# A change to a kernel

A Trainium2 kernel in raw Bass. Each change is traced through the code before it is run; then its result is given, and at the end why.

## The inputs

The reference program's inputs, by name, type and shape:

~~~text
x: float32 [4, 512, 128]
ctx_1024: float32 [4, 77, 128]
mask_SxS_bc0: bool [512, 512]
mask_BxS2_if0: int32 [4, 77]
L0_xattn_Wq: float32 [128, 128]
L0_xattn_Wk: float32 [128, 128]
L0_xattn_Wv: float32 [128, 128]
L0_xattn_hist_W: float32 [128, 256]
L0_xattn_hist_b: float32 [256]
L0_xattn_hist_ln_g: float32 [256]
L0_xattn_hist_ln_b: float32 [256]
L0_xattn_ctx_W1: float32 [256, 64]
L0_xattn_ctx_b1: float32 [64]
L0_xattn_ctx_W2: float32 [64, 1]
L0_xattn_ctx_b2: float32 [1]
L0_xattn_kg_W1: float32 [256, 128]
L0_xattn_kg_b1: float32 [128]
L0_xattn_kg_ln_g: float32 [128]
L0_xattn_kg_ln_b: float32 [128]
L0_xattn_kg_W2: float32 [128, 144]
L0_xattn_kg_b2: float32 [144]
L0_xattn_proj_W: float32 [128, 128]
L0_xattn_proj_b: float32 [128]
L0_ffn_Wfc_s: float32 [128, 512]
L0_ffn_bfc_s: float32 [512]
L0_ffn_Wproj_s: float32 [512, 128]
L0_ffn_bproj_s: float32 [128]
L0_ffn_Wr: float32 [128, 8]
L0_ffn_Wfc: float32 [8, 128, 512]
L0_ffn_bfc: float32 [8, 512]
L0_ffn_Wproj: float32 [8, 512, 128]
L0_ffn_bproj: float32 [8, 128]
L1_xattn_Wk: float32 [128, 128]
L1_xattn_bk: float32 [128]
L1_xattn_Wv: float32 [128, 128]
L1_xattn_bv: float32 [128]
L1_xattn_Wq: float32 [128, 128]
L1_xattn_bq: float32 [128]
L1_xattn_Woff: float32 [80, 128]
L1_xattn_boff: float32 [80]
L1_xattn_Wo: float32 [128, 128]
L1_xattn_bo: float32 [128]
L1_ffn_gate_w: float32 [8, 128]
L1_ffn_expert_bias: float32 [8]
L1_ffn_w1: float32 [8, 128, 352]
L1_ffn_w2: float32 [8, 352, 128]
L1_ffn_w3: float32 [8, 128, 352]
L2_xattn_wq: float32 [128, 128]
L2_xattn_wk: float32 [128, 128]
L2_xattn_wv: float32 [128, 128]
L2_xattn_wo: float32 [128, 128]
L2_ffn_W1: float32 [8, 128, 512]
L2_ffn_b1: float32 [8, 512]
L2_ffn_W2: float32 [8, 512, 128]
L2_ffn_b2: float32 [8, 128]
L2_ffn_Wr: float32 [128, 8]
L2_ffn_br: float32 [8]
L3_xattn_W_qkv: float32 [128, 384]
L3_xattn_W_proj: float32 [128, 128]
L3_xattn_b_proj: float32 [128]
L3_ffn_w_q: float32 [128, 1024]
L3_ffn_keys: float32 [8, 32, 2, 64]
L3_ffn_w_down: float32 [8192, 128]
L3_ffn_w_up: float32 [8192, 128]
~~~

## The kernel

This version passes the check below. Parts that the changes do not touch are left out, as marked.

~~~python
from contextlib import ExitStack
import numpy as np
from collections import namedtuple
import concourse.bass as bass
from concourse import mybir
ALU = mybir.AluOpType
ACT = mybir.ActivationFunctionType
F32 = mybir.dt.float32
F32R = mybir.dt.float32r
BF16 = mybir.dt.bfloat16
U32 = mybir.dt.uint32
I32 = mybir.dt.int32
U8 = mybir.dt.uint8
AX_X = mybir.AxisListType.X
P = 128
B, T, D = 4, 512, 128
NT = T // P
S2 = 77
H, HD = 16, 8
EPS = 1e-5
SCALE = HD ** -0.5
NK = 5
E = 8
# ... lines 24 to 26 left out
R = 103
RT = -(-T // R)
RI = R + 2
# ... lines 30 to 32 left out
NTT = B * NT
# ... lines 34 to 39 left out
TRASH = NBLK * BLK
# ... lines 41 to 49 left out
    def link(self, ins):
        self.n += 1
        ins.then_inc(self.sem, 1)
        self.eng.wait_ge(self.sem, self.n)
def build(nc, A, out, stop_after=99):
    with ExitStack() as ctx:
# ... lines 56 to 61 left out
        ps = ctx.enter_context(nc.psum_tensor("ps", [P, 8, 512], F32))
        ident = sb("ident", [P, P])
        shift = sb("shift", [P, 3, P])
# ... lines 65 to 101 left out
        row_of = sb("row_of", [P, 1]); in_range = sb("in_range", [P, 2])
# ... lines 103 to 106 left out
        hot = sb("hot", [P, 2, NTT, E]); picked = sb("picked", [P, 2, NTT, E])
# ... lines 108 to 121 left out
        def carve(*shape, rows=P, dt=F32):
            n = int(np.prod(shape))
            v = arena[0:rows, at[0]:at[0] + n]
            at[0] += n
            assert at[0] <= ARENA, at[0]
            if dt is not F32:
                v = v.bitcast(dt)
            names = "abcd"[:len(shape)]
            if len(shape) > 1:
                v = v.rearrange(f"p ({' '.join(names)}) -> p {' '.join(names)}",
                                **{n_: s for n_, s in zip(names, shape)})
            return v
# ... lines 134 to 197 left out
        with nc.Block() as block:
            @block.sync
            def _(sp):
# ... lines 201 to 224 left out
                for t in range(RT):
                    lo, hi = max(0, R * t - 1), min(T, R * t + R + 1)
# ... lines 227 to 258 left out
            def p_consts(ch):
                def select(out_, op, fill, base, pattern, mult):
                    ch.link(nc.gpsimd.affine_select(out=out_, in_=out_, compare_op=op, fill=fill, base=base,
                                                    pattern=pattern, channel_multiplier=mult))
# ... lines 263 to 274 left out
                nc.gpsimd.affine_select(out=tri, in_=tri, compare_op=ALU.is_gt, fill=0.0, base=0,
                                        pattern=[[-P, NT], [1, T]], channel_multiplier=-1).then_inc(p_far, 1)
            @block.gpsimd
            def _(pool):
# ... lines 279 to 295 left out
                ch.link(nc.gpsimd.affine_select(out=ident[:, :], in_=ident[:, :], compare_op=ALU.not_equal,
                                                fill=1.0, base=0, pattern=[[-1, P]], channel_multiplier=1))
                ch.link(nc.gpsimd.memset(shift[:, :, :], 0.0))
                ch.link(nc.gpsimd.affine_select(out=shift[:, :, :], in_=shift[:, :, :], compare_op=ALU.not_equal,
                                                fill=1.0, base=0, pattern=[[-1, 3], [-1, P]], channel_multiplier=1))
                ch.link(nc.gpsimd.memset(headmask[:, :], 1.0))
                ch.link(nc.gpsimd.affine_select(out=headmask[:, :], in_=headmask[:, :], compare_op=ALU.is_ge,
                                                fill=0.0, base=0, pattern=[[-HD, H]], channel_multiplier=1))
                ch.link(nc.gpsimd.affine_select(out=headmask[:, :], in_=headmask[:, :], compare_op=ALU.is_ge,
                                                fill=0.0, base=HD - 1, pattern=[[HD, H]], channel_multiplier=-1))
                ch.link(nc.gpsimd.memset(sel4, 0.0))
                ch.link(nc.gpsimd.affine_select(out=sel4, in_=sel4, compare_op=ALU.not_equal,
                                                fill=1.0, base=0, pattern=[[-1, B], [0, P]], channel_multiplier=1))
# ... lines 309 to 311 left out
                ch.link(nc.gpsimd.affine_select(out=in_range[:, 0:1], in_=in_range[:, 0:1], compare_op=ALU.not_equal, fill=0.0, base=0,
                                                pattern=[[0, 1]], channel_multiplier=1))
                ch.link(nc.gpsimd.affine_select(out=in_range[:, 1:2], in_=in_range[:, 1:2], compare_op=ALU.not_equal, fill=0.0, base=-S2,
                                                pattern=[[0, 1]], channel_multiplier=1))
# ... lines 316 to 321 left out
                ch.link(nc.gpsimd.affine_select(out=before_bf[:, :], in_=before_bf[:, :], compare_op=ALU.is_gt, fill=0.0, base=0,
                                                pattern=[[1, P]], channel_multiplier=-1))
# ... lines 324 to 331 left out
                ch.link(nc.gpsimd.affine_select(out=upto[:, :, :], in_=upto[:, :, :], compare_op=ALU.is_ge, fill=0.0, base=0,
                                                pattern=[[1, E], [-1, E]], channel_multiplier=0))
# ... lines 334 to 401 left out
            def _(dve):
# ... lines 403 to 433 left out
                nc.vector.tensor_scalar(awt, ps[0:B, 6, 0:S2], sm[:, 0:1], None, ALU.subtract).then_inc(p_dve, 1)
# ... lines 435 to 497 left out
            def _(act):
# ... lines 499 to 505 left out
                nc.scalar.copy(awc, ps[0:S2, 6, 128:128 + B]).then_inc(p_act, 1)
                act.wait_ge(p_pe, 7)
                nc.scalar.copy(ccT, ps[:, 7, 0:2 * B].rearrange("p (c b) -> p c b", c=2)).then_inc(p_act, 1)
# ... lines 509 to 511 left out
                nc.scalar.copy(khT, ps[:, 1, 0:B]).then_inc(p_act, 1)
# ... lines 513 to 521 left out
        HG = 4
# ... lines 523 to 549 left out
        xT0 = [x[:, :, :].rearrange("p t d -> p (t d)"), xn[:, :, :].rearrange("p t d -> p (t d)"), xnT, zrow[:, 0:T]]
        rows_in = [sem(f"rows_in{i}") for i in range(4)]; scattered = [sem(f"scattered{b}") for b in range(B)]; landed = [sem(f"landed{i}") for i in range(2)]
        q0_mm = lsem("q0_mm")
        m = {n: sem("m_" + n) for n in ("diff", "ediff", "bmap", "T", "xT", "w", "up", "act", "gated", "down", "y", "sup", "sact", "sdown", "sadd",
# ... lines 554 to 560 stand in the diff
                                        "kcr", "s", "exp", "sel", "pv", "pvout", "e", "ee", "num",
                                        "zero", "wide", "kv", "kT", "v", "kS", "kbd", "clean")}
        turn7 = sem("turn7"); free7_act = sem("free7_act"); free7_dve = sem("free7_dve")
        attn_sems = list(c.values()) + [turn7, free7_act, free7_dve, pool_chain, dve_chain]
# ... lines 565 to 569 left out
        low_d = nc.dram_tensor("low_d", (B, 2, H * NK, 2 * P), BF16, kind="Internal").ap()
        causal = nc.values_load(is_causal[0:1, 0:1], min_val=0, max_val=1)
        xa = x_all[:, :, :, :].rearrange("p b t d -> p (b t) d")
        def routing(n, rows, twins, turned_to, place, bank, emptied, finished, reuse):
# ... lines 574 to 586 left out
            def normed(dve, b):
# ... lines 588 to 595 left out
                for t in range(NT):
                    nc.vector.tensor_scalar(rows[b][:, t, 0:D], xa[:, NT * b + t, :], mv16[:, NT * b + t, 0:1],
                                            rstd16[:, NT * b + t:NT * b + t + 1], ALU.subtract, ALU.mult).then_inc(r["xn"], 1)
# ... lines 599 to 604 left out
            def turned(act, arrived, b):
                src = arrived("rt", b)
                reuse(act, b)
                nc.scalar.copy(turned_to(b), src).then_inc(free7_act, 1)
                if not gated:
                    nc.scalar.copy(twins[b][:, :, 0:D], rows[b][:, :, 0:D]).then_inc(r["scaled"], 1)
            def logits(pe, take, b):
                k_ = take("lg", b)
                pe.wait_ge(free7_act, emptied(place["rt", b])[0])
# ... lines 614 to 616 left out
            def take_logits(dve, ch, arrived, b):
                g = glog[:, tiles(b), :]
                lg = arrived("lg", b)[:, 0:NT * E].rearrange("p (t e) -> p t e", t=NT)
                if n == 2:
                    nc.vector.tensor_tensor(g, lg, gb[:, 1:2, :].to_broadcast([P, NT, E]), ALU.add).then_inc(free7_dve, 1)
                else:
                    nc.vector.tensor_copy(g, lg).then_inc(free7_dve, 1)
                dve.wait_ge(free7_dve, emptied(place["lg", b])[1])
                if gated:
                    ch.link(nc.vector.tensor_reduce(gs[:, tiles(b)], g, AX_X, ALU.max))
                    nc.vector.tensor_tensor(g, g, gs[:, tiles(b)].unsqueeze(2).to_broadcast([P, NT, E]), ALU.subtract).then_inc(r["max"], 1)
# ... lines 628 to 630 left out
            def pick(dve, ch, b):
                ts = tiles(b)
                chosen = glog
                if gated:
                    chosen = gsel
# ... lines 636 to 641 left out
                for t in range(NT * b, NT * b + NT):
                    nc.vector.max(gtop[:, t, :], chosen[:, t, :]).then_inc(dve_chain, 1)
                    ch.n += 1
                dve.wait_ge(dve_chain, ch.n)
                for t in range(NT * b, NT * b + NT):
                    nc.vector.max_index(gidx[:, t, :], gtop[:, t, :], chosen[:, t, :]).then_inc(dve_chain, 1)
# ... lines 648 to 650 left out
                for j in range(2):
                    nc.vector.tensor_tensor(hot[:, j, ts, :], iota_e[:, :].unsqueeze(1).to_broadcast([P, NT, E]),
                                            gidf[:, ts, j:j + 1].to_broadcast([P, NT, E]), ALU.is_equal).then_inc(dve_chain, 1)
                    ch.n += 1
                dve.wait_ge(dve_chain, ch.n)
                nc.vector.tensor_tensor(hot_bf[:, ts, :], hot[:, 0, ts, :], hot[:, 1, ts, :], ALU.add).then_inc(r["hot"], 1)
# ... lines 657 to 665 left out
            def places(pe, take, b):
                k_ = take("pl", b)
                pe.wait_ge(r["hot"], b + 1)
                count = NT + (b == B - 1)
                pl = ps[:, k_, 0:count * E].rearrange("p (t e) -> p t e", e=E)
                nc.tensor.matmul(pl, before_bf[:, :], hot_bf[:, NT * b:NT * b + count, :], start=True, stop=False)
                ahead_of = range(NT * b + count - 1)
                for t in ahead_of:
                    lo = max(t + 1 - NT * b, 0)
# ... lines 675 to 677 left out
            def slots(dve, ch, arrived, b):
# ... lines 679 to 684 left out
                dve.wait_ge(free7_dve, emptied(place["pl", b])[1])
# ... lines 686 to 691 left out
        def scatter(pool, n, b, rows, twins, lo=0, hi=NT):
# ... lines 693 to 718 left out
        def shared_hidden(act, q):
            if q:
                act.wait_ge(m["sdown"], q)
            for c in range(4):
                act.wait_ge(m["sup"], 4 * q + c + 1)
                nc.scalar.activation(hs[:, c, :], bnk(1 + c), ACT.Gelu_apprx_tanh, bias=b1_0[:, 0, c:c + 1]).then_inc(m["sact"], 1)
        def moe(n):
# ... lines 726 to 751 left out
            def summands(sp, b):
                if b >= 2:
                    sp.wait_ge(m["added"], b - 1)
                for j in range(2):
                    lo = TRASH + NTT * P * j + T * b
# ... lines 757 to 867 left out
            def combine(dve, ch, b):
                dve.wait_ge(m[f"ys{b % 2}"], 32 * (b // 2 + 1))
                for j in range(2):
                    if gated:
                        ins = nc.vector.tensor_tensor(x_all[:, b, :, :], x_all[:, b, :, :], yg[b % 2][j], ALU.add)
                    else:
                        for t in range(NT):
                            ins = nc.vector.scalar_tensor_tensor(x_all[:, b, t, :], yg[b % 2][j][:, t, :], gval[:, j, NT * b + t:NT * b + t + 1],
# ... lines 876 to 930 left out
            def scalar(act, ahead_of_blocks):
# ... lines 932 to 944 left out
                for i in range(NBLK):
                    if i >= 2:
                        act.wait_ge(m["down"], i - 1)
                    for c, (lo, w) in enumerate(chunks):
# ... lines 949 to 951 left out
                        else:
                            nc.scalar.activation(hT[:, i % 2, c, :], ps[:, 1 + i % 2 * 2 + c // 2, c % 2 * BLK:c % 2 * BLK + BLK], act_fn,
                                                 bias=b1s[:, i % 3, c:c + 1]).then_inc(m["act"], 1)
# ... lines 955 to 962 left out
            def emptied(i):
                d = sum(key[0] in ("lg", "pl") for key in uses[:i + 1])
                return i + 1 - d, d
# ... lines 966 to 978 left out
                    def arrived(*key):
                        dve.wait_ge(turn7, place[key] + 1)
                        return bnk(bank[key])
# ... lines 982 to 989 left out
                    def take(*key):
                        a_, d_ = emptied(max(place[key] - 2, -1))
                        if a_:
                            pe.wait_ge(free7_act, a_)
                        if d_:
                            pe.wait_ge(free7_dve, d_)
                        return bank[key]
# ... lines 997 to 1005 left out
                    def arrived(*key):
                        act.wait_ge(turn7, place[key] + 1)
                        return bnk(bank[key])
# ... lines 1009 to 1045 left out
        def first_causal():
# ... lines 1047 to 1063 left out
            def plan(*key):
                early = key[0] == "n" and key[1] == 0
                uses.append((key, 2 + (3 * key[2] + key[3]) % 4 if early else 7))
# ... lines 1067 to 1103 left out
            def emptied(i):
                d = sum(key[0] in by_dve for key, _ in uses[:i + 1])
                return i + 1 - d, d
# ... lines 1107 to 1120 left out
            with nc.Block() as block:
                @block.gpsimd
                def _(pool):
# ... lines 1124 to 1148 left out
                    def select(n):
                        pool.wait_ge(c["exp"], exps_after(n))
                        for kt, _ in ROUNDS[n % 3]:
                            w = min(T - P * kt, P + 2)
                            v = pt[:, :, COL[kt]:COL[kt] + w]
                            ins = nc.gpsimd.affine_select(out=v, in_=v, compare_op=ALU.is_ge, fill=0.0, base=-2,
# ... lines 1155 to 1188 left out
                    def take(*key):
                        a_, d_ = before(key)
                        if a_:
                            pe.wait_ge(free7_act, a_)
                        if d_:
                            pe.wait_ge(free7_dve, d_)
                        return bank7[key]
# ... lines 1196 to 1356 left out
                    def arrived(*key):
                        act.wait_ge(turn7, place7[key] + 1)
                        return bank7[key]
# ... lines 1360 to 1393 left out
                    def exps(G, rd):
                        n = 3 * G + rd
                        act.wait_ge(c["s"], n + 1)
                        if G:
                            act.wait_ge(c["pv"], n - 2)
                        o, w, heads = ((0, 512, 2), (512, 512, 2), (1024, 256, 4))[rd]
                        for r in range(0, 4, heads):
                            nc.scalar.activation(pt[:, r:r + heads, o:o + w], ps[:, 2 + r:2 + r + heads, 0:w], ACT.Exp, scale=SCALE)\
                                .then_inc(c["exp"], 1)
# ... lines 1403 to 1463 left out
                    def arrived(*key):
                        dve.wait_ge(turn7, place7[key] + 1)
                        return bnk(7)
# ... lines 1467 to 1797 left out
        def product_keys(place, emptied, finished):
# ... lines 1799 to 1855 left out
            def add(dve, ch, t):
                dve.wait_ge(k["act"], acted(t))
                ch.link(nc.vector.tensor_tensor(hv[:, t % 4, :], act_h[:, t % 4, :], esc[:, t % 8, :], ALU.mult))
                for h in range(PKH):
                    ins = nc.vector.scalar_tensor_tensor(xa[:, t, :], rows_g[t % 4][:, h, D:2 * D], hv[:, t % 4, h:h + 1], xa[:, t, :],
# ... lines 1861 to 1892 left out
        def cross_attention(i, blocks):
# ... lines 1894 to 1910 left out
            def plan(*key):
                uses.append((key, 7 if len(uses) % 2 == 0 else 1))
# ... lines 1913 to 1956 left out
            def emptied(n):
                v = sum(key[0] in by_dve for key, _ in uses[:n + 1])
                return n + 1 - v, v
# ... lines 1960 to 2038 left out
                def take(*key):
                    a_, d_ = before(key)
                    if a_:
                        pe.wait_ge(free7_act, a_)
                    if d_:
                        pe.wait_ge(free7_dve, d_)
                    return bank[key]
# ... lines 2046 to 2187 left out
            def ahead_scalar(act):
# ... lines 2189 to 2193 left out
                for gg in range(4):
                    act.wait_ge(c["kv"], 3 + gg)
                    k_ = (3, 4, 5, 0)[gg]
                    nc.scalar.activation(kS[:, gg, :, :], ps[:, k_, 0:B * S2].rearrange("p (b s) -> p b s", b=B), ACT.Identity,
                                         bias=row8[:, :]).then_inc(c["kS"], 1)
            def scalar(act):
                def arrived(*key):
                    act.wait_ge(turn7, place[key] + 1)
                    return bnk(bank[key])
# ... lines 2203 to 2213 left out
                def exps(G, rd):
                    n = 2 * G + rd
                    act.wait_ge(c["s"], G + 1)
                    if n >= 3:
                        act.wait_ge(c["pv"], (n - 3) // 2 + 1)
                    nc.scalar.activation(pt[:, n % 3, :, :], ps[0:S2, 2 + rd * 2:4 + rd * 2, :], ACT.Exp, scale=SCALE)\
                        .then_inc(c["exp"], 1)
# ... lines 2221 to 2280 left out
            def vector(dve, ch):
                def arrived(*key):
                    dve.wait_ge(turn7, place[key] + 1)
                    return bnk(bank[key])
# ... lines 2285 to 2292 left out
                def normed(b):
                    dve.wait_ge(c["mean"], NT * (b + 1))
                    dve.wait_ge(c["rstd"], b + 1)
                    if b:
                        dve.wait_ge(turn7, place["ln", b - 1] + 1)
                    for t in range(NT):
                        nc.vector.tensor_scalar(xn0[:, t, :], x_all[:, b, t, :], mean[:, b % 2, t, 0:1], rst[:, b % 2, t:t + 1],
                                                ALU.subtract, ALU.mult).then_inc(c["xn"], 1)
# ... lines 2301 to 2412 left out
        def sampled_attention(blocks):
            w = wa[0]
            POINTS = HG * NK
            HALF = 2 * P
            at[0] = 0
            ring = [carve(POINTS * HALF // 2, rows=S2 + 1).bitcast(BF16).rearrange("j (r n) -> j r n", r=POINTS) for _ in range(4)]
            start_of = carve(NT, H * NK)
            raw = carve(NT, H * NK); share = carve(2, NT, H * NK, 2)
            pa = carve(NT, H * NK); pb_ = carve(NT, H * NK); pi = carve(NT, H * NK, dt=I32)
            low_rows = carve(T // 2, rows=H * NK).bitcast(BF16)
# ... lines 2423 to 2428 stand in the diff
            NG_ = NT * POINTS * 2 * HD
            gk = [flat1[:, i * NG_:i * NG_ + NG_] for i in range(2)]
            gv = [flat2[:, i * NG_:i * NG_ + NG_] for i in range(2)]
            table = [(flat1, flat2)[b // 2][0:S2 + 1, 2 * NG_ + b % 2 * 768:2 * NG_ + b % 2 * 768 + 768].bitcast(BF16)
                     .rearrange("j (s h c) -> j s h c", s=3, h=H) for b in range(B)]
            q_rows = [wide_rows[:, lo:lo + T].rearrange("p (g t e) -> p g t e", g=4, t=NT) for lo in (0, T, T + NT * RW)]
# ... lines 2435 to 2437 left out
            low = zrow[:, 0:2 * NT * H * NK].rearrange("p (i t r) -> p i t r", i=2, t=NT)
            raw_table = ws2[0:S2 + 1, :, :].rearrange("j c d -> j (c d)")
            bias_table = kern[0:S2 + 1, :, :].rearrange("j b n -> j (b n)")[:, 0:T]
            ctx_pad = wqkv0[:, 0:B * (S2 + 2)].rearrange("p (b j) -> p b j", b=B)
            keys_of = lambda v: v.rearrange("j (h c) -> j h c", h=H)[:, :, 0:2 * HD].rearrange("j h (s e) -> j h s e", s=2)
            values_of = lambda v: v.rearrange("j (h c) -> j h c", h=H)[:, :, 2 * HD:4 * HD].rearrange("j h (e s) -> j h s e", s=2)
# ... lines 2444 to 2460 stand in the diff
                if b >= 2:
                    plan("lg", b - 2)
                if b + 2 < B:
# ... lines 2464 to 2469 stand in the diff
                    plan("y", b - 1)
                if b + 1 < B:
                    plan("low", b + 1)
                if b >= 2:
                    plan("pl", b - 2)
                if b + 2 < B:
                    plan("qt", b + 2); plan("off", b + 2)
                if b:
                    plan("rt", b - 1)
            plan("lg", 2)
            plan("o", 3); plan("y", 3); plan("pl", 2)
            plan("rt", 3); plan("lg", 3); plan("pl", 3)
            by_dve = ("off", "y", "lg", "pl")
            place = {key: n for n, (key, _) in enumerate(uses)}
            bank = dict(uses)
            def emptied(n):
                v = sum(key[0] in by_dve for key, _ in uses[:n + 1])
                return n + 1 - v, v
# ... lines 2488 to 2494 left out
            def reuse(act, b):
                if b:
                    act.wait_ge(turn7, place["lg", b - 1] + 1)
# ... lines 2498 to 2510 left out
            def positions(eng, ch, b):
# ... lines 2512 to 2523 left out
                eng.scalar_tensor_tensor(dx, o3, 0.5, j0, ALU.mult, ALU.subtract).then_inc(s1["fix"], 1)
                eng.wait_ge(s1["fix"], b + 1)
                ch.link(eng.tensor_scalar(share[:, b % 2, :, :, 0], dx, -1.0, 1.0, ALU.mult, ALU.add))
            def sync(sp):
                for b in range(B):
                    for g in range(4):
                        if g == 0:
                            sp.wait_ge(free7_act, emptied(place["low", b])[0])
                            sp.dma_start(low_d[b].rearrange("f r n -> r f n"), low_rows.rearrange("r (f n) -> r f n", f=2))\
                                .then_inc(s1["kept"], 16)
                            sp.wait_ge(s1["kept"], 16 * (b + 1))
                        if (b, g) == (0, 2):
                            blocks.last_rows(sp)
                        for f in range(2):
                            m_ = 2 * (4 * b + g) + f
                            if m_ >= 4:
                                sp.wait_ge(s1["pv"], 2 * m_ - 6)
                            sp.dma_start(ring[m_ % 4].rearrange("j r n -> j (r n)"),
                                         low_d[b, f, POINTS * g:POINTS * g + POINTS, :].rearrange("(a r) n -> a (r n)", a=1)
                                         .to_broadcast([S2 + 1, POINTS * HALF])).then_inc(s1[f"in{m_ % 4}"], 16)
            def gpsimd(pool, ch):
# ... lines 2545 to 2552 left out
                def table_step(b, s):
                    if s == 0:
                        pool.wait_ge(free7_act, emptied(place["kv", b])[0])
                        nc.gpsimd.tensor_tensor(raw_table, raw_table, bias_table, ALU.add).then_inc(s1["rest"], 1)
                    else:
                        pool.wait_ge(s1["tab"], 3 * b + s)
                        nc.gpsimd.tensor_tensor(raw_table, raw_table, table[b][:, s - 1, :, :].rearrange("j h c -> j (h c)"),
                                                ALU.subtract).then_inc(s1["rest"], 1)
                blocks.settled(pool)
                ch.link(nc.gpsimd.memset(ctx_pad, 0.0))
                nc.gpsimd.tensor_copy(ctx_pad[:, :, 1:S2 + 1], ctxT[:, :, :]).then_inc(s1["pad"], 1)
                nc.gpsimd.tensor_tensor(start_of, boff1[:, :].unsqueeze(1).to_broadcast([P, NT, H * NK]),
# ... lines 2565 to 2570 stand in the diff
                    ch.link(ins)
                for s in range(3):
                    table_step(0, s)
                rstd_of(1)
# ... lines 2575 to 2577 left out
                for n in range(N_UNITS):
# ... lines 2579 to 2592 left out
            def tensor(pe):
                def take(*key):
                    a_, d_ = before(key)
                    if a_:
                        pe.wait_ge(free7_act, a_)
                    if d_:
                        pe.wait_ge(free7_dve, d_)
                    return bank[key]
# ... lines 2601 to 2607 left out
                def normed(b):
                    k7 = take("ln", b)
# ... lines 2610 to 2613 left out
                def queries(b):
                    k7 = take("q", b)
                    pe.wait_ge(free7_act, emptied(place["ln", b])[0])
                    nc.tensor.matmul(bnk(k7), w["q"][:, :], xnT, start=True, stop=True).then_inc(turn7, 1)
                def query_rows(b):
                    k7 = take("qt", b)
# ... lines 2620 to 2623 left out
                def offsets(b):
                    k7 = take("off", b)
                    pe.wait_ge(free7_act, emptied(place["q", b])[0])
                    for t in range(NT):
# ... lines 2628 to 2633 stand in the diff
                    for t in range(NT):
                        mm = nc.tensor.transpose(ps[0:H * NK, k7, t * P:t * P + P], low[:, b % 2, t, :], ident[:, :])
# ... lines 2636 to 2643 stand in the diff
                        pe.wait_ge(s1["out"], i - 2)
                    for h in range(HG):
                        for p_ in range(NK):
                            col = (h % 2 * NK + p_) * 4 * HD
                            for s in range(3):
                                mm = nc.tensor.matmul(ps[:, 2 * (i % 3) + h // 2, col:col + 4 * HD],
                                                      ring[m_ % 4][:, h * NK + p_, t % 2 * P:t % 2 * P + P],
                                                      table[n // 4][:, s, n % 4 * HG + h, :], start=s == 0, stop=s == 2)
                    mm.then_inc(s1["pv"], 1)
                def outputs_turned(b):
                    k7 = take("o", b)
                    pe.wait_ge(s1["o"], 4 * b + 4)
# ... lines 2656 to 2665 left out
                pe.wait_ge(s1["pad"], 1)
                keys_values(0)
                for b in range(2):
                    normed(b)
                    queries(b)
# ... lines 2671 to 2676 stand in the diff
                    for t in range(NT):
                        fetched(n, t)
                        if (g, t) == (0, 0) and b + 1 < B:
                            keys_values(b + 1)
                        if (g, t) == (0, 1) and b >= 2:
                            R_.logits(pe, take, b - 2)
                        if (g, t) == (0, 3) and b + 2 < B:
# ... lines 2684 to 2689 stand in the diff
                            projected(b - 1)
                        if (g, t) == (2, 0) and b + 1 < B:
                            lower(b + 1)
                        if (g, t) == (2, 2) and b >= 2:
# ... lines 2694 to 2707 left out
            def scalar(act):
                def arrived(*key):
                    act.wait_ge(turn7, place[key] + 1)
                    return bnk(bank[key])
                def normed(b):
# ... lines 2713 to 2715 left out
                    nc.scalar.copy(xnT, src).then_inc(free7_act, 1)
                def queries(b):
                    src = arrived("q", b)
                    if b:
                        act.wait_ge(turn7, place["off", b - 1] + 1)
                    nc.scalar.activation(qT, src, ACT.Identity, bias=bq1[:, :]).then_inc(free7_act, 1)
                def query_rows(b):
                    src = arrived("qt", b)
                    if b >= 3:
                        act.wait_ge(s1["shift"], 4 * (b - 2))
                    nc.scalar.copy(q_rows[b % 3].rearrange("p g t e -> p t g e"), src.rearrange("p (t g e) -> p t g e", t=NT, g=4))\
                        .then_inc(free7_act, 1)
                def lower(b):
                    src = arrived("low", b)
                    if b:
                        act.wait_ge(s1["kept"], 16 * b)
                    nc.scalar.copy(low_rows, src[0:H * NK, :]).then_inc(free7_act, 1)
                def table_step(b, s):
                    if s == 0:
                        src = arrived("kv", b)[0:S2 + 1, :].rearrange("j (v s h e) -> j v s h e", v=2, s=2, h=H)
                        for v in range(2):
# ... lines 2737 to 2742 stand in the diff
                def taken(n, t):
                    i = 4 * n + t
                    act.wait_ge(s1["pv"], i + 1)
                    if n >= 2 and t == 0:
# ... lines 2747 to 2757 stand in the diff
                def joined(b):
                    src = arrived("o", b)
                    if b:
                        act.wait_ge(turn7, place["y", b - 1] + 1)
                    nc.scalar.copy(oT, src).then_inc(free7_act, 1)
                blocks.settled(act)
                table_step(0, 0)
                for b in range(2):
                    normed(b)
                    queries(b)
                    query_rows(b)
                    if b == 0:
# ... lines 2770 to 2781 stand in the diff
                            table_step(b + 1, g)
                        if (g, t) == (0, 2) and b >= 2:
                            R_.gates(act, b - 2)
# ... lines 2785 to 2796 left out
                exps(N_UNITS - 1)
# ... lines 2798 to 2801 left out
            def vector(dve, ch):
# ... lines 2803 to 2812 left out
                def normed(b):
                    dve.wait_ge(c["mean"], NT * (b + 1))
                    dve.wait_ge(c["rstd"], b + 1)
                    if b:
                        dve.wait_ge(turn7, place["ln", b - 1] + 1)
                    for t in range(NT):
                        nc.vector.tensor_scalar(xn[:, t, :], x_all[:, b, t, :], mv[:, t, 0:1], rstd[:, t:t + 1],
                                                ALU.subtract, ALU.mult).then_inc(c["xn"], 1)
                def raw_positions(b):
                    dve.wait_ge(turn7, place["off", b] + 1)
                    dve.wait_ge(s1["from"], 1)
                    if b:
                        dve.wait_ge(s1["fix"], b)
                    nc.vector.tensor_tensor(raw, bnk(bank["off", b])[:, 0:NT * H * NK].rearrange("p (t n) -> p t n", t=NT),
                                            start_of, ALU.add).then_inc(free7_dve, 1)
# ... lines 2828 to 2834 stand in the diff
                    dve.wait_ge(s1["out"], 4 * n + 4)
                    kq = gk[n % 2].rearrange("p (t r e) -> p t r e", t=NT * HG, r=2 * NK)
                    if g == 0:
                        dve.wait_ge(free7_act, emptied(place["qt", b])[0])
                        dve.wait_ge(s1["fix"], b + 1)
                    ch.link(nc.vector.tensor_tensor(kq, kq, q_rows[b % 3][:, g, :, :].rearrange("p t (h e) -> p (t h) e", h=HG)
                                                    .unsqueeze(2).to_broadcast([P, NT * HG, 2 * NK, HD]), ALU.mult))
                    ch.link(nc.vector.tensor_reduce(s2.rearrange("p t r s -> p (t r s)"), gk[n % 2].rearrange("p (r e) -> p r e", e=HD),
# ... lines 2843 to 2846 left out
                    ek = e_.rearrange("p t (h k) -> p (t h) k", k=NK)
                    ch.link(nc.vector.tensor_reduce(mx, ek, AX_X, ALU.max))
                    nc.vector.tensor_tensor(ek, ek, mx.unsqueeze(2).to_broadcast([P, NT * HG, NK]), ALU.subtract)\
                        .then_inc(s1["shift"], 1)
                def weights(n):
                    b, g = n // 4, n % 4
                    gs_ = slice(POINTS * g, POINTS * g + POINTS)
# ... lines 2854 to 2860 left out
                def outputs(n):
                    b, g = n // 4, n % 4
                    ch.link(nc.vector.reciprocal(inv, sums[n % 2]))
                    ch.link(nc.vector.tensor_reduce(got, gv[n % 2].rearrange("p (r x) -> p r x", x=2 * NK), AX_X, ALU.add))
                    if g == 0 and b >= 2:
                        dve.wait_ge(turn7, place["o", b - 2] + 1)
                    nc.vector.tensor_tensor(o_rows[b % 2][:, :, 32 * g:32 * g + 32].rearrange("p t (k h e) -> p t k h e", k=2, h=2),
                                            got.rearrange("p (t k e h) -> p t k h e", t=NT, k=2, e=HD),
                                            inv.rearrange("p (t k h) -> p t k h", t=NT, k=2).unsqueeze(4).to_broadcast([P, NT, 2, 2, HD]), ALU.mult)\
                        .then_inc(s1["o"], 1)
# ... lines 2871 to 2875 left out
                def arrived(*key):
                    dve.wait_ge(turn7, place[key] + 1)
                    return bnk(bank[key])
                norms(0)
                normed(0)
                raw_positions(0)
                dve.wait_ge(free7_dve, emptied(place["off", 0])[1])
                wrapped(nc.vector, ch, 0)
                positions(nc.vector, ch, 0)
# ... lines 2885 to 2894 stand in the diff
                    b, g = n // 4, n % 4
                    if b >= 2 and g == 3:
                        R_.slots(dve, ch, arrived, b - 2)
                    scores(n)
# ... lines 2899 to 2901 left out
                        R_.take_logits(dve, ch, arrived, 2)
                    if (b, g) == (0, 2):
                        normed(3)
                    if 2 * n + 4 < 2 * N_UNITS:
# ... lines 2906 to 2913 stand in the diff
                        wrapped(nc.vector, ch, b + 1)
                        if b >= 1:
                            dve.wait_ge(turn7, place["low", b - 1] + 1)
                        positions(nc.vector, ch, b + 1)
# ... lines 2918 to 2941 left out
def norm_vector(nc, dve, n, x, xn, stats, mv, rstd, ln_stats, ln_mean, ln_rstd, ln_xn):
# ... lines 2943 to 2949 left out
    for t in range(NT):
        nc.vector.tensor_scalar(xn[:, t, :], x[:, t, :], mv[:, t, 0:1], rstd[:, t:t + 1],
                                ALU.subtract, ALU.mult).then_inc(ln_xn, 1)
# ... lines 2953 to 2961 left out
def norm_scalar(nc, act, n, xnT, bank, ln_turned, ln_xnT):
    act.wait_ge(ln_turned, n + 1)
    nc.scalar.copy(xnT, bank).then_inc(ln_xnT, 1)
# ... lines 2965 to 3006 left out
~~~

## The check

Each version is built for the chip and then run in the instruction-level simulator with its race detector on. The run must end, and the outputs must be finite and agree with the reference within bounds. A version can fail by a data race, a semaphore race, a deadlock, NaN or inf, wrong values, a read of memory that it has not written, or a refusal by the build. The simulator fills memory that was never written with NaN and refuses most reads of bytes that still belong to an earlier tile. The race detector takes semaphore waits and drains, with what follows from them, as order. Queue order serves between TensorE's matmuls and transposes, except in the row-tile case below; on another engine it does not order a compute instruction's write after an earlier compute instruction's read, whatever the distance. It also counts as data races, when nothing orders them, two engines on one PSUM bank and 32-partition quadrant, reads included; two matmuls from different row tiles of one tiling mode into one bank and quadrant; and two Pool instructions in which different Q7 cores both read or both write the same 16 partitions, the cores being counted from each operand's start partition. A wait on an engine's compute instruction covers its earlier compute instructions. Most reads of SBUF or PSUM bytes last written under another tensor's name are refused, padding included.

## Change 1, to the kernel above

~~~diff
--- before.py
+++ after.py
@@ -554,7 +554,7 @@
                                         "added", "x0", "x1", "x2", "ys0", "ys1", "goal")}
         r = {n: sem("r_" + n) for n in ("stats", "mean", "rstd", "xn", "max", "exp", "hot", "scaled", "slot")}
         s1 = {n: sem("s1_" + n) for n in ("pad", "from", "fix", "tab", "rest", "kept", "in0", "in1", "in2", "in3",
-                                          "hot", "pv", "out", "shift", "w", "vw", "o")}
+                                          "hot", "signs", "pv", "out", "shift", "steps", "o")}
         k = {n: sem("k_" + n) for n in ("stats", "mean", "rstd", "xn", "turn", "xnT", "sim", "seen", "idx", "dot", "act", "hv", "added")}
         i0 = {n: lsem("i0_" + n) for n in ("qm", "s", "a", "c", "m", "p", "t", "pt", "o", "turn", "y")}
         c = {n: sem("c_" + n) for n in ("stats", "mean", "rstd", "xn", "nearw", "prod", "dots", "ne", "pb", "mm", "max", "mz", "kc",
@@ -2423,6 +2423,7 @@
             s2 = carve(NT, POINTS, 2)
             sw = carve(2, NT, POINTS, 2); mx = carve(NT * HG); inv = carve(NT * HG)
             se = [carve(NT, POINTS) for _ in range(2)]; sums = [carve(NT * HG) for _ in range(2)]
+            steps = carve(S2 + 1, rows=S2 + 1); half_row = carve(1)
             got = bs0[:, :]
             assert at[0] <= 14400
             flat1 = wide1[:, :, :].rearrange("p e h -> p (e h)"); flat2 = wide2[:, :, :, :].rearrange("p e c d -> p (e c d)")
@@ -2444,17 +2445,17 @@
             N_UNITS = 4 * B
             turned1 = b2_rows[:, 0:NT, :].rearrange("p a d -> p (a d)")
             uses = []
-            in_six = [("kv", 0), ("q", 0), ("off", 0), ("ln", 1), ("qt", 1), ("kv", 1), ("off", 2), ("off", 3), ("rt", 1), ("rt", 2), ("lg", 0), ("lg", 1),
+            in_six = [("kv", 0), ("q", 0), ("off", 0), ("df", 0), ("ln", 1), ("qt", 1), ("kv", 1), ("off", 2), ("off", 3), ("rt", 1), ("rt", 2), ("lg", 0), ("lg", 1),
                       ("lg", 2), ("lg", 3), ("pl", 2)] + [("o", b) for b in range(B)] + [("y", b) for b in range(3)]
             bank_of = {(name, b): 6 if (name, b) in in_six else 7
-                       for name in ("kv", "ln", "q", "qt", "off", "low", "rt", "lg", "pl", "o", "y") for b in range(B)}
+                       for name in ("kv", "ln", "q", "qt", "off", "df", "low", "rt", "lg", "pl", "o", "y") for b in range(B)}
             def plan(*key):
                 uses.append((key, bank_of[key]))
             plan("kv", 0)
             for b in range(2):
                 plan("ln", b); plan("q", b); plan("qt", b); plan("off", b)
                 if b == 0:
-                    plan("low", 0)
+                    plan("df", 0); plan("low", 0)
             for b in range(B):
                 if b + 1 < B:
                     plan("kv", b + 1)
@@ -2464,6 +2465,8 @@
                     plan("ln", b + 2)
                 if b:
                     plan("o", b - 1)
+                if b + 1 < B:
+                    plan("df", b + 1)
                 if b + 2 < B:
                     plan("q", b + 2)
                 if b:
@@ -2565,6 +2568,13 @@
                                         ref_k[:, :, :].rearrange("p h k -> p (h k)").unsqueeze(1).to_broadcast([P, NT, H * NK]),
                                         ALU.add).then_inc(s1["from"], 1)
                 rstd_of(0)
+                ch.link(nc.gpsimd.tensor_scalar(half_row, row_of[:, :], -1.0, 0.5, ALU.mult, ALU.add))
+                ch.link(nc.gpsimd.memset(steps, 0.0))
+                for fill, base, step in ((1.0, 0, -1), (-1.0, 1, -1)):
+                    ch.link(nc.gpsimd.affine_select(out=steps, in_=steps, compare_op=ALU.not_equal, fill=fill, base=base,
+                                                    pattern=[[step, S2 + 1]], channel_multiplier=1))
+                nc.gpsimd.affine_select(out=steps, in_=steps, compare_op=ALU.not_equal, fill=1.0, base=-S2,
+                                        pattern=[[-2 * S2, S2 + 1]], channel_multiplier=1).then_inc(s1["steps"], 1)
                 for part, row_, v in ((keys_of, bk1, 0), (keys_of, bk1, 1), (values_of, bv1, 0), (values_of, bv1, 1)):
                     ins = nc.gpsimd.tensor_scalar(part(bias_table)[:, :, v, :], row_[0:S2 + 1, :].rearrange("j (h e) -> j h e", h=H),
                                                   in_range[0:S2 + 1, v:v + 1], 0.5, ALU.mult, ALU.mult)
@@ -2628,6 +2638,12 @@
                         mm = nc.tensor.matmul(ps[:, k7, t * H * NK:(t + 1) * H * NK], qT[:, t * P:t * P + P], woff[:, :],
                                               start=True, stop=True)
                     mm.then_inc(turn7, 1)
+                def differences(b):
+                    k7 = take("df", b)
+                    pe.wait_ge(s1["rest"], 3 * b + 1)
+                    if b == 0:
+                        pe.wait_ge(s1["steps"], 1)
+                    nc.tensor.matmul(ps[0:S2 + 1, k7, :], steps, raw_table, start=True, stop=True).then_inc(turn7, 1)
                 def lower(b):
                     k7 = take("low", b)
                     pe.wait_ge(s1["fix"], b + 1)
@@ -2636,8 +2652,10 @@
                     mm.then_inc(turn7, 1)
                 def fetched(n, t):
                     i, m_ = 4 * n + t, 2 * n + t // 2
-                    if t % 2 == 0:
-                        pe.wait_ge(s1["hot"], m_ + 1)
+                    if t == 0:
+                        pe.wait_ge(s1["hot"], n + 1)
+                    if t == 2:
+                        pe.wait_ge(s1["signs"], n + 1)
                     if n % 4 == 0 and t == 0:
                         pe.wait_ge(s1["tab"], 3 * (n // 4) + 3)
                     if i >= 3:
@@ -2671,6 +2689,7 @@
                     query_rows(b)
                     offsets(b)
                     if b == 0:
+                        differences(0)
                         lower(0)
                 for n in range(N_UNITS):
                     b, g = n // 4, n % 4
@@ -2684,6 +2703,8 @@
                             normed(b + 2)
                         if (g, t) == (1, 0) and b:
                             outputs_turned(b - 1)
+                        if (g, t) == (1, 1) and b + 1 < B:
+                            differences(b + 1)
                         if (g, t) == (1, 2) and b + 2 < B:
                             queries(b + 2)
                         if (g, t) == (1, 3) and b:
@@ -2737,6 +2758,10 @@
                             nc.scalar.activation(keys_of(raw_table)[:, :, v, :], src[:, v, 0, :, :], ACT.Copy, scale=0.5)
                             ins = nc.scalar.activation(values_of(raw_table)[:, :, v, :], src[:, v, 1, :, :], ACT.Copy, scale=0.5)
                         ins.then_inc(free7_act, 1)
+                    elif s == 1:
+                        src = arrived("df", b)[0:S2 + 1, :]
+                        nc.scalar.copy(raw_table, src).then_inc(free7_act, 1)
+                        nc.scalar.copy(table[b][:, 0, :, :].rearrange("j h c -> j (h c)"), src).then_inc(s1["tab"], 1)
                     else:
                         act.wait_ge(s1["rest"], 3 * b + s)
                         nc.scalar.copy(table[b][:, s - 1, :, :].rearrange("j h c -> j (h c)"), raw_table).then_inc(s1["tab"], 1)
@@ -2747,11 +2772,25 @@
                         act.wait_ge(s1["o"], n - 1)
                     src = ps[:, 2 * (i % 3):2 * (i % 3) + 2, 0:2 * NK * 4 * HD].rearrange("p k (r c) -> p k r c", c=4 * HD)
                     M = POINTS * 2 * HD
-                    nc.scalar.copy(gk[n % 2][:, M * t:M * t + M].rearrange("p (k r e) -> p k r e", k=2, r=2 * NK),
-                                   src[:, :, :, 0:2 * HD])
-                    ins = nc.scalar.copy(gv[n % 2][:, M * t:M * t + M].rearrange("p (k e r s) -> p k r e s", k=2, e=HD, s=2),
-                                         src[:, :, :, 2 * HD:4 * HD].rearrange("p k r (e s) -> p k r e s", s=2))
-                    ins.then_inc(s1["out"], 1)
+                    keys = gk[n % 2][:, M * t:M * t + M].rearrange("p (k r e) -> p k r e", k=2, r=2 * NK)
+                    values = gv[n % 2][:, M * t:M * t + M].rearrange("p (k e r s) -> p k r e s", k=2, e=HD, s=2)
+                    of_values = src[:, :, :, 2 * HD:4 * HD].rearrange("p k r (e s) -> p k r e s", s=2)
+                    if t < 2:
+                        nc.scalar.copy(keys, src[:, :, :, 0:2 * HD])
+                        nc.scalar.copy(values, of_values).then_inc(s1["out"], 1)
+                    else:
+                        nc.scalar.activation(keys, src[:, :, :, 0:2 * HD], ACT.Copy, scale=0.5)
+                        nc.scalar.activation(values[:, 0], of_values[:, 0], ACT.Copy, scale=0.5)
+                        nc.scalar.activation(values[:, 1], of_values[:, 1], ACT.Copy, scale=0.5).then_inc(s1["out"], 1)
+                def signs(n, lo, hi):
+                    m_ = 2 * n + 1
+                    act.wait_ge(s1[f"in{m_ % 4}"], 16 * (m_ // 4 + 1))
+                    width = POINTS * HALF // 4
+                    for part in range(lo, hi):
+                        v = ring[m_ % 4].rearrange("j r n -> j (r n)")[:, part * width:(part + 1) * width]
+                        ins = nc.scalar.activation(v, v, ACT.Sign, bias=half_row[0:S2 + 1, :])
+                    if hi == 4:
+                        ins.then_inc(s1["signs"], 1)
                 def exps(n):
                     act.wait_ge(s1["shift"], n + 1)
                     nc.scalar.activation(se[n % 2], se[n % 2], ACT.Exp, scale=SCALE).then_inc(c["exp"], 1)
@@ -2770,12 +2809,16 @@
                         for s in range(1, 4):
                             table_step(0, s)
                         lower(0)
+                act.wait_ge(s1["steps"], 1)
+                signs(0, 0, 4)
                 for n in range(N_UNITS):
                     b, g = n // 4, n % 4
-                    if n:
-                        exps(n - 1)
                     for t in range(NT):
+                        if n and t == 2:
+                            exps(n - 1)
                         taken(n, t)
+                        if n + 1 < N_UNITS and t >= 2:
+                            signs(n + 1, *((0, 1) if t == 2 else (1, 4)))
                         if (g, t) == (0, 0) and b + 1 < B:
                             table_step(b + 1, 0)
                         if t == 1 and g and b + 1 < B:
@@ -2828,7 +2871,7 @@
                 def chosen(m_):
                     dve.wait_ge(s1[f"in{m_ % 4}"], 16 * (m_ // 4 + 1))
                     v = ring[m_ % 4].rearrange("j r n -> j (r n)")
-                    nc.vector.tensor_scalar(v, v, row_of[0:S2 + 1, :], None, ALU.is_equal).then_inc(s1["hot"], 1)
+                    nc.vector.tensor_scalar(v, v, row_of[0:S2 + 1, :], 0.5, ALU.is_ge, ALU.subtract).then_inc(s1["hot"], 1)
                 def scores(n):
                     b, g = n // 4, n % 4
                     gs_ = slice(POINTS * g, POINTS * g + POINTS)
@@ -2885,10 +2928,8 @@
                 norms(1)
                 normed(1)
                 chosen(0)
-                chosen(1)
                 raw_positions(1)
                 chosen(2)
-                chosen(3)
                 norms(2)
                 normed(2)
                 for n in range(N_UNITS):
@@ -2906,8 +2947,6 @@
                         chosen(2 * n + 4)
                     weights(n)
                     outputs(n)
-                    if 2 * n + 5 < 2 * N_UNITS:
-                        chosen(2 * n + 5)
                     if b + 1 < B and g == 0:
                         if b == 0:
                             dve.wait_ge(free7_dve, emptied(place["off", 1])[1])
~~~

### Trace

1. Hunks in order.
- Semaphores: s1 loses "w","vw" and gains "signs","steps".
- Arena: `steps` [78,78] and `half_row` [128,1] are carved.
- Plan: ("df",b) enters `uses`. df0 takes bank 6 and the other df take bank 7.
- Pool: builds `half_row` and `steps`.
- PE: `differences(b)` is added. `fetched` waits on hot at t=0 and on signs at t=2.
- ACT: `table_step` s==1 reads the df bank and writes `raw_table` and `table[b][:,0]`. `taken` scales by 0.5 for t>=2. `signs` rewrites odd ring slots. `exps` moves to t==2.
- DVE: `chosen` becomes is_ge minus 0.5, for even m_ only.

2. Space. Ring 4*2560=10240. start_of gives 10560, raw 10880, share 12160, pa/pb_/pi 13120, low_rows 13376, s2 13536, sw 13856, mx+inv 13888, se 14048, sums 14080, steps and half_row 14159. This is within the assert at 14400.

3. Is the matrix right? `steps[k,m]` gets 1 where k-m=0, -1 where 1+k-m=0, and 1 where k-77-154m=0, which is only (77,0). The matmul computes lhsT.T @ rhs, so D[0]=T0+T77 and D[m]=T[m]-T[m-1]. With factors ±0.5, and r the last row that gets +0.5, the sum is 0.5*D0 + (T[r]-T0) - 0.5*(T77-T0) = T[r] for r in 0..77. What bounds low is in lines left out. The Sign half uses low-row+0.5, which is never zero for an integer, giving ±1, and the 0.5 scale on t=2,3 brings it to ±0.5. Frames t=2,3 use m_=2n+1, the odd slot. The values agree.

4. Operands. The df matmul has a [78,78] stationary and a [78,512] moving operand and writes 512 fp32, one bank. `values[:, 0]` and `of_values[:, 0]` are both p r e s views with equal shapes. `half_row[0:S2+1, :]` is a [P,1] bias. Pool touches SBUF only. Everything is legal.

5. Are `steps` and `half_row` written before they are read? The Pool chain ends in `.then_inc(s1["steps"], 1)`. PE waits for 1 in `differences(0)`. ACT runs `act.wait_ge(s1["steps"], 1)` before `signs(0, 0, 4)`. `half_row` precedes it in the linked chain. Closed.

6. Hot and signs counts. chosen(0) and chosen(2), then 2n+4 in trip n: hot reaches n+1 for unit n. Signs for unit 0 come before the loop, and for unit n+1 at t=2 (part 0) and t=3 (parts 1 to 3, with the increment). `fetched(n,2)` needs n+1. For n=0 that is 1, for n=7 it is 8, and for n=15 it is 16 from trip 14. All are met.

7. Can signs deadlock? signs(n+1) waits for ring DMA m_=2n+3, which waits for pv >= 2*(2n+3)-6 = 4n, meaning that unit n-1 is finished on PE. For n=3 the DMA also needs low of b=1, which ACT should free in g=2; that ACT line is left out, but the PE line `(g, t) == (2, 0)` puts the production there. exps(n-1) at t=2 needs shift n, whose DVE scores(n-1) needs out 4n, already given. No cycle appears.

8. Bank plan. uses: kv0(6) ln0(7) q0(6) qt0(7) off0(6) df0(6) low0(7) ln1(6) q1(7) qt1(6) off1(7) kv1(6) ln2(7) df1(7) q2(7) low1(7), and so on. PE issues kv at (0,0), ln at (0,3), o at (1,0), df at (1,1), q at (1,2), y at (1,3) and low at (2,0), the plan's order. ACT's order for o and ln stands in lines left out; df1 is at `t == 1 and g`.

9. Raw table hand-over. Pool's s=0 add gives rest=3b+1, and PE waits for exactly that. ACT waits for turn7 of df before it overwrites `raw_table`, so PE's read is over. Pool's s=1 subtraction waits for tab >= 3b+1, given by the second ACT copy, which covers the first. SBUF is ordered.

10. PSUM hand-over of the df bank. The lines are:
`nc.scalar.copy(raw_table, src).then_inc(free7_act, 1)`
`nc.scalar.copy(table[b][:, 0, ...], src).then_inc(s1["tab"], 1)`
Both read `src`, the df bank, yet the bank is declared free by the first. Does something else hold the next writer until the second is done?

11. df0, bank 6, next user ln1. The Pool code runs `table_step(0, s)` for s=0..2 and then `rstd_of(1)`. Its s=1 step waits for tab >= 1, which is the second copy. DVE `normed(1)` waits for c["rstd"] >= 2 and PE needs the resulting xn (PE's line is left out). That path probably orders df0 by chance.

12. df1, place 13, bank 7, next user q2, place 14, bank 7. PE in trip n=1:
- t=1: differences(1).
- t=2: fetched(1,2), i=6, waits for signs >= 2 (from ACT's trip n=0) and out >= 4 (ACT's fourth increment, at taken(0,3)). hot is not waited on at t=2, and tab only at n%4==0, t==0.
- Then `queries(2)`: take("q",2), a wait for ln2's release, and a matmul into bank 7.

`before` is left out, but its largest satisfiable ACT count is that of place 13, which is the increment of df1's first copy. Any higher one would be low1 or later, produced after q2. The other increments named predate taken(1,1). So nothing reachable from these waits follows the second copy.

13. ACT's side is taken(1,1), then table_step(1,1): copy one, increment, copy two still reading bank 7 over partitions 0..77. PE, released by copy one, writes all of bank 7. The DVE side does not help, since `queries` has no DVE wait beyond take's count of released banks. The PSUM page of the Trainium skill says a TensorE write and a ScalarE read on the same bank and quadrant need a semaphore guard, and ACT's FIFO does not hold PE back. The write and the read are unordered.

14. df2 (place 21, bank 7) is followed directly by q3 (place 22, bank 7) in the same pattern. df3 is followed in bank 7 by low3, at (2,0), where fetched(8+2,0) waits for out >= 38 and hot, so its case is looser and possibly ordered.

15. Weighing. The arithmetic, space, counts and progress hold. The fault met first is the release of the df bank by the first of two ACT reads, seen at df1 against q2, and it holds on every schedule because the missing edge does not depend on timing. The forecast is a data race in PSUM bank 7 between ACT's copy into `table[1][:, 0]` and PE's `queries(2)` matmul.

Verdict before the run: it fails with a data race (chance of passing: 5 in 100).

### Result

The version failed with a data race.

~~~text
PsumBankConflict: PSUM bank conflict (core 0): PE WRITE(ps) and the earlier Activation READ(ps) both use PSUM bank 7, partitions 0-31, and nothing orders them: the earlier instruction is Activation instruction #460 and engine PE is only synchronized with Activation instructions through #459.
Prior Instruction I-13798 : ACT TensorCopy out=[dt.bfloat16@wide1_set+6656:[[8192, 78], [1, 512]]] in=[dt.float32@ps_set+3584:[[4096, 78], [1, 512]]]  update:S[s1_tab]++1
Current Instruction I-9717 :  PE Matmult wait:S[free7_act]>=11 out=[dt.float32@ps_set+3584:[[4096, 128], [1, 512]]] in=[dt.float32@xnTp_set+2:[[515, 128], [1, 512]], dt.float32@wq1_set:[[128, 128], [1, 128]]] start_tensor_calc=True stop_tensor_calc=True tile_size=(128, 128) tile_position=(0, 0)  update:S[turn7]++1
~~~

## Trying a fix

Steps 10, 12 and 13 found it. Activation #460 is the copy into `table[1][:, 0]`; #459, the copy into `raw_table`, already releases df1 as release 12 of `free7_act`. The PE matmul from `xnTp`, with weights `wq1`, is `queries(2)` in bank 7.

~~~diff
--- before.py
+++ after.py
@@ -2560,4 +2560,5 @@
                     else:
                         pool.wait_ge(s1["tab"], 3 * b + s)
+                        pool.wait_ge(free7_act, emptied(place["df", b])[0])
                         nc.gpsimd.tensor_tensor(raw_table, raw_table, table[b][:, s - 1, :, :].rearrange("j h c -> j (h c)"),
                                                 ALU.subtract).then_inc(s1["rest"], 1)
@@ -2761,6 +2762,6 @@
                     elif s == 1:
                         src = arrived("df", b)[0:S2 + 1, :]
-                        nc.scalar.copy(raw_table, src).then_inc(free7_act, 1)
-                        nc.scalar.copy(table[b][:, 0, :, :].rearrange("j h c -> j (h c)"), src).then_inc(s1["tab"], 1)
+                        nc.scalar.copy(raw_table, src).then_inc(s1["tab"], 1)
+                        nc.scalar.copy(table[b][:, 0, :, :].rearrange("j h c -> j (h c)"), src).then_inc(free7_act, 1)
                     else:
                         act.wait_ge(s1["rest"], 3 * b + s)
~~~

The release now follows both reads of the df bank for every b. `tab` keeps three increments per table, and the added Pool wait covers the copy into `table[b][:, 0]` before Pool reads it. For df0 that count is 5, for df1 it is 12. The new wait relies on ACT keeping the planned release order, partly in left-out lines. A hidden fault in the arena's new tail or in the moved `exps` is the larger risk. Chance of passing: 77 in 100.

The patched version passed the check.

The run confirms that the data race is gone and that no other fault showed in the simulator; the patched version was not run on a chip. The patch cures the fault, since the release now follows both reads. The Pool wait is needed at s=1 and adds nothing at s=2, where s=1 already met the same count. Pool still starts after both copies, so no overlap is given up. The forecast's remark on release order rests partly on left-out lines.

## Why change 1 failed

The rule is the check's, and the PSUM page of the Trainium skill has it too: a TensorE write beside a ScalarE read in one bank and quadrant raises `PSUM_COLLISION`, and the reader mostly gets wrong data. On a chip this version could give wrong values (not run).

Before the change, the s=1 step copied from `raw_table`, in SBUF. Only s=0 read PSUM, and its `ins.then_inc(free7_act, 1)` sits on the last read.

The trace in hindsight. The verdict before the run was right. Steps 10, 12 and 13 decided it: the release sits on the first of two reads, and no wait of PE before `queries(2)` follows the second.

Step 12 has one slip: the next higher ACT count, 13, is the release of `("q", 2)` itself, not that of low1; it too can only come after the matmul, so the conclusion stands. Step 12 also leaned on `before`, left out; "through #459" settles that PE's order ends just before the second copy. Step 11 rests on a left-out PE line. Step 14's "possibly ordered" for df3 does not follow from `out` >= 38, which reaches only `taken(9, 1)`, issued by ACT before that table step. What likely orders df3 is the wait of `lower(3)` for `fix` >= 4: DVE gives that count after `weights(8)` and `outputs(8)`, which need `exps(8)`, and ACT issues `exps(8)` at t=2 of trip 9, after both copies. The wait in `weights` is in left-out lines. The df2 and q3 pair of step 14 is likely the same fault. The patched version mends them all, since one `elif` branch serves every b.

To carry over. When a change makes one engine read a PSUM bank twice, check that the increment that frees the bank sits on the last read, on a later compute instruction or a drain of that engine, or on that engine behind a drain or wait that covers that read, or that another wait of the bank's next writer covers that read. If the increments or the reads are swapped, check again which semaphore covers each copy's output and each copy's reads.
